# A change to a kernel

A Trainium2 kernel in raw Bass. Each change is traced through the code before it is run; then its result is given, and at the end why.

## The inputs

From the reference program:

~~~python
kernel_name = 'mk_xattn_ffn_d1_seqx_r4_74ba36'
~~~

The reference program's inputs, by name, type and shape:

~~~text
x: float32 [64, 128, 512]
ctx_512: float32 [64, 128, 128]
L0_xattn_Wc: float32 [512, 512]
L0_xattn_bc: float32 [512]
L0_ffn_w_gating: float32 [2, 512, 2048]
L0_ffn_w_linear: float32 [2048, 512]
~~~

## The kernel

This version passes the check below.

~~~python
from contextlib import ExitStack
import concourse.bass as bass
from concourse import mybir
F32 = mybir.dt.float32
F32R = mybir.dt.float32r
BF16 = mybir.dt.bfloat16
FP16 = mybir.dt.float16
FP8 = mybir.dt.float8e4
I32 = mybir.dt.int32
ALU = mybir.AluOpType
ACT = mybir.ActivationFunctionType
AX = mybir.AxisListType
P = 128
EPS = 1e-5
def build(nc, x, ctx_in, Wc, bc, w_gating, w_linear, out):
    NB, S, D = x.shape
    DK = ctx_in.shape[2]
    HD = 32
    G = DK // HD
    H = D // HD
    HG = H // G
    KR = 3 * HD
    SCALE = float(HD) ** -0.5
    HID = w_linear.shape[0]
    KC = D // P
    MC = HID // P
    RB = 4
    NQ = NB // RB
    GC = 2 * KC * HID
    assert (S, D, DK, G, HG, KC) == (P, 512, P, 4, 4, 4) and NB % 2 == 0 and NQ % 2 == 0
    x1_dram = nc.dram_tensor("x1_scratch", [NB, S, D], F32, kind="Internal").ap()
    es = ExitStack()
    with es:
        esW = ExitStack()
        esA = ExitStack()
        esB = ExitStack()
        def sb(name, shape, dt, stack=es):
            return stack.enter_context(nc.sbuf_tensor(name, shape, dt))
        def sem(name):
            return es.enter_context(nc.semaphore(name))
        wg_f32 = sb("wg_f32", [P, GC], F32)
        wg8 = sb("wg8", [P, 2, KC, HID], FP8)
        wl8 = sb("wl8", [P, MC, D], FP8)
        ident_f = sb("ident_f", [P, P], F32)
        ident_b = sb("ident_b", [P, P], BF16)
        neg_half = sb("neg_half", [P, RB], F32)
        wl_f32 = sb("wl_f32", [P, MC * D], F32, esW)
        x_t = [sb(f"x_t{i}", [P, D], F32, esA) for i in range(2)]
        xs = [sb(f"xs{i}", [P, H, 3, HD], FP16, esA) for i in range(2)]
        qT = [sb(f"qT{i}", [P, H * S], FP16, esA) for i in range(2)]
        ident_h = sb("ident_h", [P, P], FP16, esA)
        ones_f = sb("ones_f", [P, HD], F32, esA)
        bc_rows = sb("bc_rows", [P, D], F32, esA)
        wcT_hi = sb("wcT_hi", [P, KC, D], F32R, esA)
        wcT_lo = sb("wcT_lo", [P, KC, D], F32R, esA)
        ctx_t = [sb(f"ctx_t{i}", [P, DK], F32, esA) for i in range(2)]
        v_t = [sb(f"v_t{i}", [P, DK], F32, esA) for i in range(2)]
        xr_t = [sb(f"xr_t{i}", [P, D], F32, esA) for i in range(2)]
        stats = sb("stats", [P, 6], F32, esA)
        mv = [sb(f"mv{i}", [P, 2], F32, esA) for i in range(2)]
        var_eps = sb("var_eps", [P, 1], F32, esA)
        rstd = [sb(f"rstd{i}", [P, 1], F32, esA) for i in range(2)]
        amax = [sb(f"amax{i}", [P, 1], F32, esA) for i in range(2)]
        gmax = [sb(f"gmax{i}", [P, 1], F32, esA) for i in range(2)]
        gmax_pos = sb("gmax_pos", [P, 1], F32, esA)
        pow2 = [sb(f"pow2{i}", [P, 1], F32, esA) for i in range(2)]
        inv_pow2 = [sb(f"inv_pow2{i}", [P, 1], F32, esA) for i in range(2)]
        exp_scale = [sb(f"exp_scale{i}", [P, 1], F32, esA) for i in range(2)]
        xn = sb("xn", [P, D], F32, esA)
        ks = [sb(f"ks{i}", [P, G, 3, HD], FP16, esA) for i in range(2)]
        kT = [sb(f"kT{i}", [P, G * S], FP16, esA) for i in range(2)]
        negmax = [sb(f"negmax{i}", [P, H], FP16, esA) for i in range(2)]
        negmaxT = [sb(f"negmaxT{i}", [H, S], FP16, esA) for i in range(2)]
        probs = sb("probs", [P, G, HG, S], F32, esA)
        ln_den = sb("ln_den", [P, D], F32, esA)
        rcp0 = sb("rcp0", [P, D], F32, esA)
        den_rcp0 = sb("den_rcp0", [P, D], F32, esA)
        neg_rcp = sb("neg_rcp", [P, D], F32, esA)
        attn = sb("attn", [P, D], F32, esA)
        attn_hi = [sb(f"attn_hi{i}", [P, D], F32R, esA) for i in range(2)]
        attn_lo = [sb(f"attn_lo{i}", [P, D], F32R, esA) for i in range(2)]
        x1_t = [sb(f"x1_t{i}", [P, D], F32, esA) for i in range(2)]
        wc_f32 = probs[:, :, :, :].rearrange("p g j s -> p g (j s)")
        wcT_f32 = [xn, attn]
        esA.close()
        esW.close()
        x1b = [sb(f"x1b{i}", [P, RB, D], F32, esB) for i in range(2)]
        statsb = sb("statsb", [P, RB, 6], F32, esB)
        mvb = sb("mvb", [P, RB, 2], F32, esB)
        var_epsb = sb("var_epsb", [P, RB], F32, esB)
        rstdb = sb("rstdb", [P, RB], F32, esB)
        xq8 = sb("xq8", [P, RB, D], FP8, esB)
        xqb = sb("xqb", [P, RB, D], BF16, esB)
        xqT = sb("xqT", [P, KC, RB * S], BF16, esB)
        assert 4 * (2 * RB * D + RB * 10) + RB * D * 3 + KC * RB * S * 2 <= 4 * MC * D
        sb("spare", [P, 4 * MC * D - (4 * (2 * RB * D + RB * 10) + RB * D * 3 + KC * RB * S * 2)], FP8, esB)
        gate = [sb(f"gate{i}", [P, RB * S], BF16, esB) for i in range(2)]
        act8 = sb("act8", [P, MC, RB * S], FP8, esB)
        y16 = [sb(f"y16{i}", [P, D], BF16, esB) for i in range(2)]
        out_t = [sb(f"out_t{i}", [P, D], F32, esB) for i in range(2)]
        es.enter_context(esB)
        bank = [es.enter_context(nc.psum_tensor(f"bank{i}", [P, 512], F32)) for i in range(8)]
        max_bank = [bank[i] for i in (2, 0, 1, 2)]
        exp_bank = [bank[i] for i in (0, 1, 2, 0)]
        t_bank = [b[:, :].bitcast(FP16) for b in bank[3:5]]
        num_bank, den_bank, proj_bank = bank[5:8]
        tb_bank = [b[:, :].bitcast(BF16) for b in bank[3:5]]
        g_bank, f_bank, d_bank = bank[0:2], [bank[2], bank[5]], bank[6:8]
        c_pool, c_dve, wc_in, bc_in, wc_turned = map(sem, ("c_pool", "c_dve", "wc_in", "bc_in", "wc_turned"))
        wct_f, wct_hi, wct_lo = map(sem, ("wct_f", "wct_hi", "wct_lo"))
        x_in = [sem(f"x_in{i}") for i in range(2)]
        ctx_ld = [sem(f"ctx_ld{i}") for i in range(2)]
        v_in = [sem(f"v_in{i}") for i in range(2)]
        xr_in = [sem(f"xr_in{i}") for i in range(2)]
        x1_out = [sem(f"x1_out{i}") for i in range(2)]
        stats_done, mv_done, amax_done = map(sem, ("stats_done", "mv_done", "amax_done"))
        vareps_done, rstd_done, gmax_done = map(sem, ("vareps_done", "rstd_done", "gmax_done"))
        pos_done, pow2_done, inv_done, escale_done = map(sem, ("pos_done", "pow2_done", "inv_done", "escale_done"))
        xn_done, xshi_done, xslo_done = map(sem, ("xn_done", "xshi_done", "xslo_done"))
        kshi_done, kslo_done = map(sem, ("kshi_done", "kslo_done"))
        kt_done, kT_ready = map(sem, ("kt_done", "kT_ready"))
        qt_done, qT_ready = map(sem, ("qt_done", "qT_ready"))
        s1_done, max_done = map(sem, ("s1_done", "max_done"))
        s2_done, exp_done = map(sem, ("s2_done", "exp_done"))
        nt_done, nt_copied = map(sem, ("nt_done", "nt_copied"))
        neg_in = [sem(f"neg_in{i}") for i in range(2)]
        pv_done, ln_done, rcp0_done = map(sem, ("pv_done", "ln_done", "rcp0_done"))
        dr_done, rcp_done, attn_done = map(sem, ("dr_done", "rcp_done", "attn_done"))
        ahi_done, alo_done = map(sem, ("ahi_done", "alo_done"))
        proj_done, xrb_done, x1_done = map(sem, ("proj_done", "xrb_done", "x1_done"))
        w_in = [sem(f"w_in{i}") for i in range(2)]
        wl_done, wg_act, wg_dve = map(sem, ("wl_done", "wg_act", "wg_dve"))
        x1b_in = [sem(f"x1b_in{i}") for i in range(2)]
        b_stats, b_mv, b_vareps, b_rstd, b_xq8, b_xqb = map(
            sem, ("b_stats", "b_mv", "b_vareps", "b_rstd", "b_xq8", "b_xqb"))
        bt_done, bt_act, bt_dve = map(sem, ("bt_done", "bt_act", "bt_dve"))
        up_g, up_f, gelu_done, act_done = map(sem, ("up_g", "up_f", "gelu_done", "act_done"))
        down_done, y_done, o_done = map(sem, ("down_done", "y_done", "o_done"))
        o_out = [sem(f"o_out{i}") for i in range(2)]
        block = es.enter_context(nc.Block())
        LOOP_A = (3, (NB - 4) // 2)
        def phase_a(eng, step):
            for s in range(-3, 2 * LOOP_A[0]):
                step(s, s % 2, s, s)
            with eng.Fori(*LOOP_A) as i:
                for par in range(2):
                    step(2 * i + par, par, 2 * LOOP_A[0] + par, 2 * LOOP_A[1] - 2 + par)
            for s in range(2 * LOOP_A[1], NB):
                step(s, s % 2, s, s)
        def on(k, low, high):
            return low + k >= 0 and high + k < NB
        def twice(n, par):
            return (n - par) // 2 + 1 if isinstance(n, int) else None
        GP = 8
        def wg_f32_part(c):
            return wg_f32[:].rearrange("p (r f) -> p r f", f=HID)[:, :, c * HID // GP:(c + 1) * HID // GP]
        def wg8_part(c):
            return wg8[:].rearrange("p m c f -> p (m c) f")[:, :, c * HID // GP:(c + 1) * HID // GP]
        @block.sync
        def _(sp):
            sp.dma_start(x_t[0][:], x[0]).then_inc(x_in[0], 16)
            sp.dma_start(ctx_t[0][:], ctx_in[0]).then_inc(ctx_ld[0], 16)
            sp.dma_start(wc_f32, Wc.rearrange("(c p) f -> p c f", p=P)).then_inc(wc_in, 16)
            sp.dma_start(bc_rows[:], bc.rearrange("(a n) -> a n", a=1).broadcast_to([P, D])).then_inc(bc_in, 16)
            def step(s, par, low, high):
                if on(0, low, high):
                    if low >= 2:
                        sp.wait_ge(pv_done, s - 1)
                    sp.dma_start(v_t[par][:], ctx_in[s]).then_inc(v_in[par], 16)
                if on(-4, low, high):
                    sp.wait_ge(x1_done, s - 3)
                    sp.dma_start(x1_dram[s - 4], x1_t[par][:]).then_inc(x1_out[par], 16)
                if on(-2, low, high):
                    sp.dma_start(xr_t[par][:], x[s - 2]).then_inc(xr_in[par], 16)
                if on(4, low, high):
                    if low + 2 >= 0:
                        sp.wait_ge(xn_done, s + 3)
                    sp.dma_start(x_t[par][:], x[s + 4]).then_inc(x_in[par], 16)
                if on(0, low, high):
                    sp.wait_ge(nt_copied, s + 1)
                    sp.dma_start(qT[par][KR:KR + 1, :].rearrange("o (h t) -> o h t", h=H),
                                 negmaxT[par][:]).then_inc(neg_in[par], 16)
                if on(4, low, high):
                    if low + 2 >= 0:
                        sp.wait_ge(kslo_done, s + 3)
                    sp.dma_start(ctx_t[par][:], ctx_in[s + 4]).then_inc(ctx_ld[par], 16)
            wg_pieces = w_gating.rearrange("m (c p) f -> (m c) p f", p=P)
            wl_pieces = w_linear.rearrange("(i c p) f -> i p c f", c=2, p=P)
            assert 2 * KC == MC // 2 < LOOP_A[1] - LOOP_A[0]
            for s in range(-3, 2 * LOOP_A[0]):
                step(s, s % 2, s, s)
            with sp.Fori(LOOP_A[0], LOOP_A[0] + 2 * KC) as i:
                w = i - LOOP_A[0]
                step(2 * i, 0, 2 * LOOP_A[0], 2 * LOOP_A[0] + 4 * KC - 2)
                sp.dma_start(wg_f32[:, bass.ts(w, HID)], wg_pieces[w]).then_inc(w_in[0], 16)
                step(2 * i + 1, 1, 2 * LOOP_A[0] + 1, 2 * LOOP_A[0] + 4 * KC - 1)
                sp.dma_start(wl_f32[:, bass.ts(w, 2 * D)].rearrange("p (c f) -> p c f", c=2),
                             wl_pieces[w]).then_inc(w_in[1], 16)
            with sp.Fori(LOOP_A[0] + 2 * KC, LOOP_A[1]) as i:
                for par in range(2):
                    step(2 * i + par, par, 2 * LOOP_A[0] + 4 * KC + par, 2 * LOOP_A[1] - 2 + par)
            for s in range(2 * LOOP_A[1], NB):
                step(s, s % 2, s, s)
            def load_x1(q, slot):
                sp.dma_start(x1b[slot][:], x1_dram[bass.ts(q, RB)].rearrange("k p d -> p k d")).then_inc(x1b_in[slot], 16)
            sp.wait_ge(wl_done, 4)
            for i in range(2):
                sp.wait_ge(x1_out[i], 16 * RB // 2)
            load_x1(0, 0)
            for s in range(NB, NB + 4):
                step(s, s % 2, s, s)
            for i in range(2):
                sp.wait_ge(x1_out[i], 16 * (NB // 2))
            def step_b(q, par, low):
                if low >= 1:
                    sp.wait_ge(o_done, RB * q)
                if low < NQ - 1:
                    load_x1(q + 1, 1 - par)
                for k in range(RB):
                    sp.wait_ge(o_done, RB * q + k + 1)
                    sp.dma_start(out[RB * q + k], out_t[k % 2][:]).then_inc(o_out[k % 2], 16)
            step_b(0, 0, 0)
            with sp.Fori(0, (NQ - 2) // 2) as i:
                step_b(2 * i + 1, 1, 1)
                step_b(2 * i + 2, 0, 2)
            step_b(NQ - 1, 1, NQ - 1)
            for i in range(2):
                sp.wait_ge(o_out[i], 16 * (NB // 2))
        @block.gpsimd
        def _(pool):
            nc.gpsimd.memset(ident_f[:], 0.0).then_inc(c_pool, 1)
            nc.gpsimd.memset(neg_half[:], -0.5).then_inc(c_pool, 1)
            pool.wait_ge(c_pool, 2)
            nc.gpsimd.affine_select(out=ident_f[:], in_=ident_f[:], compare_op=ALU.not_equal, fill=1.0,
                                    base=0, pattern=[[-1, P]], channel_multiplier=1).then_inc(c_pool, 1)
            def step(s, par, low, high):
                if on(-3, low, high):
                    n, slot = s - 3, 1 - par
                    if low == 3:
                        pool.wait_ge(bc_in, 16)
                    pool.wait_ge(xr_in[slot], 16 * half(n, slot))
                    nc.gpsimd.tensor_tensor(xr_t[slot][:], xr_t[slot][:], bc_rows[:], ALU.add).then_inc(xrb_done, 1)
                if on(2, low, high):
                    n = s + 2
                    pool.wait_ge(xshi_done, n + 1)
                    nc.gpsimd.tensor_tensor(xs[par][:, :, 1, :], xn[:].rearrange("p (h d) -> p h d", h=H),
                                            xs[par][:, :, 0, :], ALU.subtract).then_inc(xslo_done, 1)
                if on(3, low, high):
                    n, to = s + 3, 1 - par
                    pool.wait_ge(mv_done, n + 1)
                    pool.nop(nofuse=True)
                    nc.gpsimd.tensor_scalar(var_eps[:], mv[to][:, 1:2], EPS, None, ALU.add).then_inc(vareps_done, 1)
                    pool.wait_ge(vareps_done, n + 1)
                    nc.gpsimd.tensor_tensor(rstd[to][:], var_eps[:], neg_half[:, 0:1], ALU.pow).then_inc(rstd_done, 1)
                    pool.wait_ge(amax_done, n + 1)
                    pool.nop(nofuse=True)
                    nc.gpsimd.partition_all_reduce(gmax[to][:], amax[to][:], P,
                                                   bass.bass_isa.ReduceOp.max).then_inc(gmax_done, 1)
                if on(-2, low, high):
                    n = s - 2
                    pool.wait_ge(ahi_done, n + 1)
                    nc.gpsimd.tensor_tensor(attn_lo[par][:], attn[:], attn_hi[par][:].bitcast(F32),
                                            ALU.subtract).then_inc(alo_done, 1)
            phase_a(pool, step)
            def rstd_b(q):
                pool.wait_ge(b_mv, RB * (q + 1))
                pool.nop(nofuse=True)
                nc.gpsimd.tensor_scalar(var_epsb[:], mvb[:, :, 1], EPS, None, ALU.add).then_inc(b_vareps, 1)
                pool.wait_ge(b_vareps, q + 1)
                nc.gpsimd.tensor_tensor(rstdb[:], var_epsb[:], neg_half[:], ALU.pow).then_inc(b_rstd, 1)
            rstd_b(0)
            for s in range(NB, NB + 3):
                step(s, s % 2, s, s)
            with pool.Fori(1, NQ) as q:
                rstd_b(q)
        @block.scalar
        def _(act):
            nc.scalar.preload_act_table_set("natural_log_exp_and_others")
            def exps(n, slot, groups):
                for g in groups:
                    if g == 0:
                        act.wait_ge(escale_done, n + 1)
                    act.wait_ge(s2_done, G * n + g + 1)
                    nc.scalar.activation(probs[:, g].rearrange("p j s -> p (j s)"),
                                         exp_bank[g][:], ACT.Exp,
                                         scale=exp_scale[slot][:]).then_inc(exp_done, 1)
            def queries_copied(n, to, low, h):
                act.wait_ge(qt_done, 2 * n + h + 1)
                if low >= 1 and h == 0:
                    act.wait_ge(s2_done, G * n - G)
                nc.scalar.activation(qT[to][0:KR, h * 1024:(h + 1) * 1024],
                                     t_bank[(to + 1 + h) % 2][0:KR, :], ACT.Copy).then_inc(qT_ready, 1)
            def step(s, par, low, high):
                back = on(-1, low, high)
                if back:
                    exps(s - 1, 1 - par, (0, 1))
                if on(2, low, high):
                    n = s + 2
                    act.wait_ge(xn_done, n + 1)
                    if low >= 0:
                        act.wait_ge(qt_done, 2 * n - 2)
                    nc.scalar.activation(xs[par][:, :, 0::2, :],
                                         xn[:].rearrange("p (h d) -> p h d", h=H).unsqueeze(2)
                                         .broadcast_to([P, H, 2, HD]), ACT.Copy).then_inc(xshi_done, 1)
                if back:
                    exps(s - 1, 1 - par, (2,))
                if on(2, low, high):
                    n = s + 2
                    act.wait_ge(inv_done, n + 1)
                    if low >= 0:
                        act.wait_ge(kt_done, n - 1)
                    nc.scalar.activation(ks[par][:, :, 0:2, :],
                                         ctx_t[par][:].rearrange("p (g d) -> p g d", g=G).unsqueeze(2)
                                         .broadcast_to([P, G, 2, HD]),
                                         ACT.Copy, scale=inv_pow2[par][:]).then_inc(kshi_done, 1)
                if back:
                    exps(s - 1, 1 - par, (3,))
                if on(1, low, high):
                    queries_copied(s + 1, 1 - par, low, 0)
                if on(-2, low, high):
                    n = s - 2
                    act.wait_ge(attn_done, n + 1)
                    if low >= 4:
                        act.wait_ge(proj_done, n - 1)
                    nc.scalar.activation(attn_hi[par][:], attn[:], ACT.Copy).then_inc(ahi_done, 1)
                if on(1, low, high):
                    queries_copied(s + 1, 1 - par, low, 1)
                if back:
                    n = s - 1
                    act.wait_ge(pv_done, n + 1)
                    nc.scalar.activation(ln_den[:], den_bank[:], ACT.Ln).then_inc(ln_done, 1)
                    act.wait_ge(ln_done, n + 1)
                    if low >= 2:
                        act.wait_ge(rcp_done, n)
                    nc.scalar.activation(rcp0[:], ln_den[:], ACT.Exp, scale=-1.0).then_inc(rcp0_done, 1)
                if NB - 4 <= low < NB - 1:
                    if low == NB - 4:
                        act.wait_ge(w_in[1], 16 * MC // 2)
                    for c in {NB - 4: (0,), NB - 3: (1,), NB - 2: (2, 3)}[low]:
                        nc.scalar.activation(wl8[:, 4 * c:4 * c + 4, :],
                                             wl_f32[:, c * 2048:(c + 1) * 2048].rearrange("p (c f) -> p c f", c=4),
                                             ACT.Copy, saturate=False).then_inc(wl_done, 1)
            phase_a(act, step)
            def gating_to_fp8(c):
                nc.scalar.activation(wg8_part(c), wg_f32_part(c), ACT.Copy, saturate=False).then_inc(wg_act, 1)
            def cast_b(q):
                act.wait_ge(b_xq8, RB * (q + 1))
                act.nop(nofuse=True)
                nc.scalar.activation(xqb[:], xq8[:], ACT.Copy).then_inc(b_xqb, 1)
            def turned_b(q):
                act.wait_ge(bt_done, 2 * q + 1)
                nc.scalar.activation(xqT[:, 0:2, :].rearrange("p c t -> p (c t)"), tb_bank[0][:], ACT.Copy).then_inc(bt_act, 1)
            def step_b(q, low):
                for m in range(MC):
                    act.wait_ge(up_g, MC * q + m + 1)
                    if low >= 1 or m >= 2:
                        act.wait_ge(act_done, MC * q + m - 1)
                    nc.scalar.activation(gate[m % 2][:], g_bank[m % 2][:], ACT.Gelu_apprx_tanh).then_inc(gelu_done, 1)
                    if low == 0 and m in (3, 7):
                        gating_to_fp8((m + 5) // 2)
                    if m == 12 and low < NQ - 1:
                        cast_b(q + 1)
                if low < NQ - 1:
                    turned_b(q + 1)
                for k in range(RB):
                    act.wait_ge(down_done, RB * q + k + 1)
                    if low >= 1 or k >= 2:
                        act.wait_ge(o_done, RB * q + k - 1)
                    nc.scalar.activation(y16[k % 2][:], d_bank[k % 2][:], ACT.Copy).then_inc(y_done, 1)
            act.wait_ge(w_in[0], 16 * 2 * KC)
            gating_to_fp8(0)
            cast_b(0)
            step(NB, 0, NB, NB)
            turned_b(0)
            step(NB + 1, 1, NB + 1, NB + 1)
            gating_to_fp8(2)
            step_b(0, 0)
            with act.Fori(1, NQ - 1) as q:
                step_b(q, 1)
            step_b(NQ - 1, NQ - 1)
        @block.tensor
        def _(pe):
            pe.wait_ge(c_pool, 3)
            pe.wait_ge(wc_in, 16)
            for c in range(KC):
                for r in range(KC):
                    mm = nc.tensor.transpose(bank[c][:, r * P:(r + 1) * P], wc_f32[:, r, c * P:(c + 1) * P], ident_f[:])
                mm.then_inc(wc_turned, 1)
            pe.wait_ge(c_dve, 5)
            def scores_for_max(s, par, low, g):
                if g == 0:
                    if low == 0:
                        pe.wait_ge(wct_f, KC)
                    pe.wait_ge(kT_ready, s + 1)
                    pe.wait_ge(qT_ready, 2 * s + 1)
                    if low >= 1:
                        pe.wait_ge(max_done, G * s)
                if g == 2:
                    pe.wait_ge(qT_ready, 2 * s + 2)
                if g >= 1 and low >= 1:
                    pe.wait_ge(exp_done, G * s - G + g)
                elif g == 3:
                    pe.wait_ge(max_done, 1)
                for j in range(HG):
                    h = g * HG + j
                    mm = nc.tensor.matmul(max_bank[g][:, j * S:(j + 1) * S], qT[par][0:KR, h * S:(h + 1) * S],
                                          kT[par][0:KR, g * S:(g + 1) * S], start=True, stop=True)
                mm.then_inc(s1_done, 1)
            def scores_for_exp(n, slot, low, high, g):
                if g == 0:
                    pe.wait_ge(neg_in[slot], 16 * half(n, slot))
                    if low >= 2:
                        pe.wait_ge(exp_done, G * n)
                later = on(0, low, high)
                if g == 0 and low == 1:
                    pe.wait_ge(max_done, 2)
                if g == 1:
                    pe.wait_ge(max_done, G * n + 3)
                if g == 2:
                    pe.wait_ge(max_done, G * n + (G + 1 if later else G))
                if g == 3:
                    if later:
                        pe.wait_ge(max_done, G * n + G + 2)
                    else:
                        pe.wait_ge(exp_done, G * n + 1)
                nc.tensor.matmul(exp_bank[g][:], kT[slot][0:KR + 1, g * S:(g + 1) * S],
                                 qT[slot][0:KR + 1, g * HG * S:(g + 1) * HG * S],
                                 start=True, stop=True).then_inc(s2_done, 1)
            def values(n, was, low, g):
                if g == 0:
                    pe.wait_ge(v_in[was], 16 * half(n, was))
                    if low >= 2:
                        pe.wait_ge(attn_done, n)
                pe.wait_ge(exp_done, G * n + g + 1)
                for j in range(HG):
                    nc.tensor.matmul(num_bank[j * HD:(j + 1) * HD, g * S:(g + 1) * S],
                                     v_t[was][:, g * HD:(g + 1) * HD], probs[:, g, j, :], start=True, stop=True)
            def queries_turned(to, h2):
                for h in range(8):
                    mm = nc.tensor.transpose(t_bank[(to + 1 + h2) % 2][0:KR, h * S:(h + 1) * S],
                                             xs[to][:, 8 * h2 + h].rearrange("p a d -> p (a d)"), ident_h[:])
                mm.then_inc(qt_done, 1)
            def projection(n, par, low, term):
                if term == 0:
                    pe.wait_ge(ahi_done, n + 1)
                    if low == 2:
                        pe.wait_ge(wct_lo, KC)
                    else:
                        pe.wait_ge(x1_done, n)
                if term == 2:
                    pe.wait_ge(alo_done, n + 1)
                a = (attn_hi, attn_hi, attn_lo)[term][par]
                w = (wcT_hi, wcT_lo, wcT_hi)[term]
                for c in range(KC):
                    mm = nc.tensor.matmul(proj_bank[:], a[:, c * S:(c + 1) * S], w[:, c, :],
                                          start=(term == 0 and c == 0), stop=(term == 2 and c == KC - 1))
                if term == 2:
                    mm.then_inc(proj_done, 1)
            def step(s, par, low, high):
                here, back, ahead = on(0, low, high), on(-1, low, high), on(1, low, high)
                was = to = 1 - par
                if back:
                    scores_for_exp(s - 1, was, low, high, 0)
                    scores_for_exp(s - 1, was, low, high, 1)
                if here:
                    scores_for_max(s, par, low, 0)
                if on(-3, low, high):
                    projection(s - 3, was, low, 1)
                if here:
                    scores_for_max(s, par, low, 1)
                    scores_for_max(s, par, low, 2)
                if back:
                    scores_for_exp(s - 1, was, low, high, 2)
                if on(-3, low, high):
                    projection(s - 3, was, low, 2)
                if back:
                    scores_for_exp(s - 1, was, low, high, 3)
                if here:
                    scores_for_max(s, par, low, 3)
                if ahead:
                    n = s + 1
                    pe.wait_ge(kslo_done, n + 1)
                    if low >= 0:
                        pe.wait_ge(qT_ready, 2 * n - 1)
                    elif low == -1:
                        pe.wait_ge(wct_f, KC)
                    for g in range(G):
                        mm = nc.tensor.transpose(t_bank[to][0:KR, g * S:(g + 1) * S],
                                                 ks[to][:, g].rearrange("p a d -> p (a d)"), ident_h[:])
                    mm.then_inc(kt_done, 1)
                    pe.wait_ge(xslo_done, n + 1)
                    if low >= 0:
                        pe.wait_ge(qT_ready, 2 * n)
                    queries_turned(to, 0)
                if back:
                    for g in range(3):
                        values(s - 1, was, low, g)
                if here:
                    pe.wait_ge(max_done, G * s + G)
                    pe.wait_ge(qT_ready, 2 * s + 1)
                    nc.tensor.transpose(t_bank[to][0:H, G * S:(G + 1) * S], negmax[par][:],
                                        ident_h[:]).then_inc(nt_done, 1)
                if back:
                    values(s - 1, was, low, 3)
                if ahead:
                    pe.wait_ge(kT_ready, s + 2)
                    if low >= 0:
                        pe.wait_ge(nt_copied, s + 1)
                    queries_turned(to, 1)
                if back:
                    if low >= 2:
                        pe.wait_ge(dr_done, s - 1)
                    for j in range(HG):
                        mm = nc.tensor.matmul(den_bank[j * HD:(j + 1) * HD, :], ones_f[:], probs[:, :, j, :],
                                              start=True, stop=True)
                    mm.then_inc(pv_done, 1)
                if on(-2, low, high):
                    projection(s - 2, par, low, 0)
            phase_a(pe, step)
            def turn_b(q, low):
                pe.wait_ge(b_xqb, q + 1)
                if low == 0:
                    pe.wait_ge(qT_ready, 2 * NB)
                    pe.wait_ge(kT_ready, NB)
                    pe.wait_ge(nt_copied, NB)
                else:
                    pe.wait_ge(bt_act, q)
                    pe.wait_ge(bt_dve, q)
                for u in range(2):
                    for c in range(2):
                        for k in range(RB):
                            f = 2 * u + c
                            mm = nc.tensor.transpose(tb_bank[u][:, (c * RB + k) * S:(c * RB + k + 1) * S],
                                                     xqb[:, k, f * P:(f + 1) * P], ident_b[:])
                    mm.then_inc(bt_done, 1)
            def up(q, low, m):
                for mat, (b, done) in enumerate(((g_bank, up_g), (f_bank, up_f))):
                    if low == 0:
                        if m == 0 and mat == 0:
                            pe.wait_ge(exp_done, G * NB)
                        if m == 1 and mat == 1:
                            pe.wait_ge(attn_done, NB)
                        if m % 4 == 0:
                            pe.wait_ge(wg_act, m // 4 + 1)
                        if m % 4 == 2:
                            pe.wait_ge(wg_dve, m // 4 + 1)
                    if low >= 1 or m >= 2:
                        if mat == 0:
                            pe.wait_ge(gelu_done, MC * q + m - 1)
                        else:
                            pe.wait_ge(act_done, MC * q + m - 1)
                    pe.nop(nofuse=True)
                    for c in range(KC):
                        mm = nc.tensor.matmul(b[m % 2][:], wg8[:, mat, c, m * P:(m + 1) * P], xqT[:, c, :],
                                              start=(c == 0), stop=(c == KC - 1))
                    mm.then_inc(done, 1)
            def down(q, low, k):
                if low == 0 and k == 0:
                    pe.wait_ge(wl_done, 4)
                    pe.wait_ge(x1_done, NB)
                if low >= 1 or k >= 2:
                    pe.wait_ge(y_done, RB * q + k - 1)
                for m in range(MC):
                    if k == 0:
                        pe.wait_ge(act_done, MC * q + m + 1)
                    if k == 0 or m == 0:
                        pe.nop(nofuse=True)
                    mm = nc.tensor.matmul(d_bank[k % 2][:], act8[:, m, k * S:(k + 1) * S], wl8[:, m, :],
                                          start=(m == 0), stop=(m == MC - 1))
                mm.then_inc(down_done, 1)
            def step_b(q, low):
                pe.wait_ge(bt_act, q + 1)
                pe.wait_ge(bt_dve, q + 1)
                for m in range(MC):
                    up(q, low, m)
                    if low == 0 and m == 1:
                        for term in range(3):
                            projection(NB - 1, 1, NB + 1, term)
                if low < NQ - 1:
                    turn_b(q + 1, 1)
                for k in range(RB):
                    down(q, low, k)
            step(NB, 0, NB, NB)
            turn_b(0, 0)
            for term in (1, 2):
                projection(NB - 2, 0, NB + 1, term)
            step_b(0, 0)
            with pe.Fori(1, NQ - 1) as q:
                step_b(q, 1)
            step_b(NQ - 1, NQ - 1)
        @block.vector
        def _(dve):
            nc.vector.memset(ones_f[:], 1.0).then_inc(c_dve, 1)
            for i in range(2):
                nc.vector.memset(kT[i][KR:KR + 1, :], 1.0).then_inc(c_dve, 1)
            dve.wait_ge(c_pool, 3)
            nc.vector.tensor_copy(ident_h[:], ident_f[:]).then_inc(c_dve, 1)
            nc.vector.tensor_copy(ident_b[:], ident_f[:]).then_inc(c_dve, 1)
            def turn_wc():
                for c in range(KC):
                    dve.wait_ge(wc_turned, c + 1)
                    if c >= 2:
                        dve.wait_ge(wct_lo, c - 1)
                    f = wcT_f32[c % 2]
                    nc.vector.tensor_copy(f[:], bank[c][:]).then_inc(wct_f, 1)
                    dve.wait_ge(wct_f, c + 1)
                    nc.vector.tensor_copy(wcT_hi[:, c, :], f[:]).then_inc(wct_hi, 1)
                    dve.wait_ge(wct_hi, c + 1)
                    nc.vector.tensor_tensor(wcT_lo[:, c, :], f[:], wcT_hi[:, c, :].bitcast(F32),
                                            ALU.subtract).then_inc(wct_lo, 1)
                dve.wait_ge(wct_lo, KC)
            turn_wc()
            def maximum(s, par, g):
                dve.wait_ge(s1_done, G * s + g + 1)
                nc.vector.tensor_reduce(negmax[par][:, g * HG:(g + 1) * HG],
                                        max_bank[g][:].rearrange("p (j t) -> p j t", j=HG),
                                        AX.X, ALU.max, negate=True).then_inc(max_done, 1)
            def step(s, par, low, high):
                here, div, ahead, far = (on(k, low, high) for k in (0, -2, 1, 3))
                to = 1 - par
                if div:
                    dve.wait_ge(rcp0_done, s - 1)
                    nc.vector.tensor_tensor(den_rcp0[:], den_bank[:], rcp0[:], ALU.mult).then_inc(dr_done, 1)
                if here:
                    maximum(s, par, 0)
                    maximum(s, par, 1)
                if div:
                    dve.wait_ge(dr_done, s - 1)
                    nc.vector.scalar_tensor_tensor(out=neg_rcp[:], in0=den_rcp0[:], scalar=2.0, in1=rcp0[:],
                                                   op0=ALU.subtract, op1=ALU.mult).then_inc(rcp_done, 1)
                    dve.wait_ge(rcp_done, s - 1)
                    if low >= 3:
                        dve.wait_ge(alo_done, s - 2)
                    nc.vector.scalar_tensor_tensor(out=attn[:], in0=num_bank[:], scalar=-1.0, in1=neg_rcp[:],
                                                   op0=ALU.mult, op1=ALU.mult).then_inc(attn_done, 1)
                if here:
                    maximum(s, par, 2)
                    maximum(s, par, 3)
                    dve.wait_ge(nt_done, s + 1)
                    if low >= 2:
                        dve.wait_ge(neg_in[par], 16 * (half(s, par) - 1))
                    nc.vector.tensor_copy(negmaxT[par][:], t_bank[to][0:H, G * S:(G + 1) * S]).then_inc(nt_copied, 1)
                if ahead:
                    n = s + 1
                    dve.wait_ge(kt_done, n + 1)
                    if low >= 1:
                        dve.wait_ge(s2_done, G * s)
                    nc.vector.tensor_copy(kT[to][0:KR, :], t_bank[to][0:KR, 0:G * S]).then_inc(kT_ready, 1)
                    if low >= 1:
                        dve.wait_ge(exp_done, G * s)
                    nc.vector.tensor_scalar(exp_scale[to][:], pow2[to][:], SCALE, None, ALU.mult).then_inc(escale_done, 1)
                if far:
                    n = s + 3
                    dve.wait_ge(x_in[to], 16 * half(n, to))
                    nc.vector.bn_stats(stats[:], x_t[to][:]).then_inc(stats_done, 1)
                if on(-3, low, high):
                    n = s - 3
                    dve.wait_ge(proj_done, n + 1)
                    dve.wait_ge(xrb_done, n + 1)
                    if low >= 5:
                        dve.wait_ge(x1_out[to], 16 * (half(n, to) - 1))
                    nc.vector.tensor_tensor(x1_t[to][:], proj_bank[:], xr_t[to][:], ALU.add).then_inc(x1_done, 1)
                if far:
                    n = s + 3
                    dve.wait_ge(stats_done, n + 1)
                    dve.nop(nofuse=True)
                    nc.vector.bn_aggr(mv[to][:], stats[:]).then_inc(mv_done, 1)
                    dve.wait_ge(ctx_ld[to], 16 * half(n, to))
                    nc.vector.tensor_reduce(amax[to][:], ctx_t[to][:], AX.X, ALU.max,
                                            apply_absolute_value=True).then_inc(amax_done, 1)
                if on(2, low, high):
                    n = s + 2
                    dve.wait_ge(kshi_done, n + 1)
                    nc.vector.scalar_tensor_tensor(out=ks[par][:, :, 2, :],
                                                   in0=ctx_t[par][:].rearrange("p (g d) -> p g d", g=G),
                                                   scalar=inv_pow2[par][:], in1=ks[par][:, :, 0, :],
                                                   op0=ALU.mult, op1=ALU.subtract).then_inc(kslo_done, 1)
                if far:
                    n = s + 3
                    dve.wait_ge(gmax_done, n + 1)
                    nc.vector.tensor_scalar(gmax_pos[:], gmax[to][:], 2.0 ** -100, None, ALU.max).then_inc(pos_done, 1)
                    dve.wait_ge(rstd_done, n + 1)
                    if low + 3 >= 1:
                        dve.wait_ge(xslo_done, n)
                    nc.vector.tensor_scalar(xn[:], x_t[to][:], mv[to][:, 0:1], rstd[to][:],
                                            ALU.subtract, ALU.mult).then_inc(xn_done, 1)
                    dve.wait_ge(pos_done, n + 1)
                    nc.vector.tensor_scalar(pow2[to][:].bitcast(I32), gmax_pos[:].bitcast(I32), 0x7F800000, None,
                                            ALU.bitwise_and).then_inc(pow2_done, 1)
                    dve.wait_ge(pow2_done, n + 1)
                    nc.vector.reciprocal(inv_pow2[to][:], pow2[to][:]).then_inc(inv_done, 1)
            phase_a(dve, step)
            def gating_to_fp8(c):
                nc.vector.tensor_copy(wg8_part(c), wg_f32_part(c), saturate=False).then_inc(wg_dve, 1)
            def stats_b(q, slot, low, k):
                if k == 0:
                    dve.wait_ge(x1b_in[slot], 16 * half(q, slot))
                nc.vector.bn_stats(statsb[:, k, :], x1b[slot][:, k, :]).then_inc(b_stats, 1)
                dve.wait_ge(b_stats, RB * q + k + 1)
                dve.nop(nofuse=True)
                nc.vector.bn_aggr(mvb[:, k, :], statsb[:, k, :]).then_inc(b_mv, 1)
            def quant_b(q, slot, low):
                dve.wait_ge(b_rstd, q + 1)
                if low >= 1:
                    dve.wait_ge(b_xqb, q)
                dve.nop(nofuse=True)
                for k in range(RB):
                    nc.vector.tensor_scalar(xq8[:, k, :], x1b[slot][:, k, :], mvb[:, k, 0:1], rstdb[:, k:k + 1],
                                            ALU.subtract, ALU.mult, saturate=False).then_inc(b_xq8, 1)
            def turned_b(q):
                dve.wait_ge(bt_done, 2 * q + 2)
                nc.vector.tensor_copy(xqT[:, 2:4, :].rearrange("p c t -> p (c t)"), tb_bank[1][:]).then_inc(bt_dve, 1)
            def step_b(q, par, low):
                for m in range(MC):
                    dve.wait_ge(up_f, MC * q + m + 1)
                    dve.wait_ge(gelu_done, MC * q + m + 1)
                    if m == 0 and low >= 1:
                        dve.wait_ge(down_done, RB * q)
                    dve.nop(nofuse=True)
                    nc.vector.tensor_tensor(act8[:, m, :], f_bank[m % 2][:], gate[m % 2][:], ALU.mult,
                                            saturate=False).then_inc(act_done, 1)
                    if low == 0 and m == 1:
                        step(NB + 2, 0, NB + 2, NB + 2)
                    if low == 0 and m in (2, 6, 10):
                        gating_to_fp8(m // 2 + 2)
                    if low < NQ - 1:
                        if m in (3, 4, 5, 6):
                            stats_b(q + 1, 1 - par, 1, m - 3)
                        if m == 9:
                            quant_b(q + 1, 1 - par, 1)
                if low < NQ - 1:
                    turned_b(q + 1)
                for k in range(RB):
                    dve.wait_ge(y_done, RB * q + k + 1)
                    if low >= 1 or k >= 2:
                        dve.wait_ge(o_out[k % 2], 32 * q + 16 * (k // 2))
                    nc.vector.tensor_tensor(out_t[k % 2][:], x1b[par][:, k, :], y16[k % 2][:], ALU.add).then_inc(o_done, 1)
            for k in range(RB):
                stats_b(0, 0, 0, k)
            quant_b(0, 0, 0)
            step(NB, 0, NB, NB)
            dve.wait_ge(w_in[0], 16 * 2 * KC)
            gating_to_fp8(1)
            turned_b(0)
            step(NB + 1, 1, NB + 1, NB + 1)
            step_b(0, 0, 0)
            with dve.Fori(0, (NQ - 2) // 2) as i:
                step_b(2 * i + 1, 1, 1)
                step_b(2 * i + 2, 0, 2)
            step_b(NQ - 1, 1, NQ - 1)
def half(n, par):
    return (n - par) // 2 + 1
_INS = ["x", "ctx_512", "L0_xattn_Wc", "L0_xattn_bc", "L0_ffn_w_gating", "L0_ffn_w_linear"]
def kernel(**inputs):
    import numpy as np
    import concourse.bacc as bacc
    from concourse.bass_utils import run_bass_kernel_spmd
    nc = bacc.Bacc("TRN2", target_bir_lowering=False, num_devices=1)
    arrays, args = {}, []
    for name in _INS:
        a = np.ascontiguousarray(inputs[name])
        arrays[f"in_{name}"] = a
        args.append(nc.dram_tensor(f"in_{name}", a.shape, mybir.dt.from_np(a.dtype), kind="ExternalInput").ap())
    out = nc.dram_tensor("out", inputs["x"].shape, F32, kind="ExternalOutput").ap()
    build(nc, *args, out)
    r = run_bass_kernel_spmd(nc, [arrays], core_ids=[0])
    return r.results[0]["out"]
~~~

## The check

Each version is built for the chip and then run in the instruction-level simulator with its race detector on. The run must end, and the outputs must be finite and agree with the reference within bounds. A version can fail by a data race, a semaphore race, a deadlock, NaN or inf, wrong values, a read of memory that it has not written, or a refusal by the build. The simulator fills memory that was never written with NaN and refuses most reads of bytes that still belong to an earlier tile. The race detector takes semaphore waits and drains, with what follows from them, as order. Queue order serves between TensorE's matmuls and transposes, except in the row-tile case below; on another engine it does not order a compute instruction's write after an earlier compute instruction's read, whatever the distance. It also counts as data races, when nothing orders them, two engines on one PSUM bank and 32-partition quadrant, reads included; two matmuls from different row tiles of one tiling mode into one bank and quadrant; and two Pool instructions in which different Q7 cores both read or both write the same 16 partitions, the cores being counted from each operand's start partition. A wait on an engine's compute instruction covers its earlier compute instructions. Most reads of SBUF or PSUM bytes last written under another tensor's name are refused, padding included.

## Change 1, to the kernel above

~~~diff
--- before.py
+++ after.py
@@ -315,14 +315,14 @@
                                          ACT.Copy, scale=inv_pow2[par][:]).then_inc(kshi_done, 1)
                 if back:
                     exps(s - 1, 1 - par, (3,))
-                if on(1, low, high):
-                    queries_copied(s + 1, 1 - par, low, 0)
                 if on(-2, low, high):
                     n = s - 2
                     act.wait_ge(attn_done, n + 1)
                     if low >= 4:
                         act.wait_ge(proj_done, n - 1)
                     nc.scalar.activation(attn_hi[par][:], attn[:], ACT.Copy).then_inc(ahi_done, 1)
+                if on(1, low, high):
+                    queries_copied(s + 1, 1 - par, low, 0)
                 if on(1, low, high):
                     queries_copied(s + 1, 1 - par, low, 1)
                 if back:
@@ -459,11 +459,11 @@
             def step(s, par, low, high):
                 here, back, ahead = on(0, low, high), on(-1, low, high), on(1, low, high)
                 was = to = 1 - par
+                if here:
+                    scores_for_max(s, par, low, 0)
                 if back:
                     scores_for_exp(s - 1, was, low, high, 0)
                     scores_for_exp(s - 1, was, low, high, 1)
-                if here:
-                    scores_for_max(s, par, low, 0)
                 if on(-3, low, high):
                     projection(s - 3, was, low, 1)
                 if here:
@@ -618,12 +618,21 @@
             def step(s, par, low, high):
                 here, div, ahead, far = (on(k, low, high) for k in (0, -2, 1, 3))
                 to = 1 - par
+                if far:
+                    n = s + 3
+                    dve.wait_ge(x_in[to], 16 * half(n, to))
+                    nc.vector.bn_stats(stats[:], x_t[to][:]).then_inc(stats_done, 1)
                 if div:
                     dve.wait_ge(rcp0_done, s - 1)
                     nc.vector.tensor_tensor(den_rcp0[:], den_bank[:], rcp0[:], ALU.mult).then_inc(dr_done, 1)
                 if here:
                     maximum(s, par, 0)
                     maximum(s, par, 1)
+                if far:
+                    n = s + 3
+                    dve.wait_ge(stats_done, n + 1)
+                    dve.nop(nofuse=True)
+                    nc.vector.bn_aggr(mv[to][:], stats[:]).then_inc(mv_done, 1)
                 if div:
                     dve.wait_ge(dr_done, s - 1)
                     nc.vector.scalar_tensor_tensor(out=neg_rcp[:], in0=den_rcp0[:], scalar=2.0, in1=rcp0[:],
@@ -636,10 +645,6 @@
                 if here:
                     maximum(s, par, 2)
                     maximum(s, par, 3)
-                    dve.wait_ge(nt_done, s + 1)
-                    if low >= 2:
-                        dve.wait_ge(neg_in[par], 16 * (half(s, par) - 1))
-                    nc.vector.tensor_copy(negmaxT[par][:], t_bank[to][0:H, G * S:(G + 1) * S]).then_inc(nt_copied, 1)
                 if ahead:
                     n = s + 1
                     dve.wait_ge(kt_done, n + 1)
@@ -651,8 +656,14 @@
                     nc.vector.tensor_scalar(exp_scale[to][:], pow2[to][:], SCALE, None, ALU.mult).then_inc(escale_done, 1)
                 if far:
                     n = s + 3
-                    dve.wait_ge(x_in[to], 16 * half(n, to))
-                    nc.vector.bn_stats(stats[:], x_t[to][:]).then_inc(stats_done, 1)
+                    dve.wait_ge(ctx_ld[to], 16 * half(n, to))
+                    nc.vector.tensor_reduce(amax[to][:], ctx_t[to][:], AX.X, ALU.max,
+                                            apply_absolute_value=True).then_inc(amax_done, 1)
+                if here:
+                    dve.wait_ge(nt_done, s + 1)
+                    if low >= 2:
+                        dve.wait_ge(neg_in[par], 16 * (half(s, par) - 1))
+                    nc.vector.tensor_copy(negmaxT[par][:], t_bank[to][0:H, G * S:(G + 1) * S]).then_inc(nt_copied, 1)
                 if on(-3, low, high):
                     n = s - 3
                     dve.wait_ge(proj_done, n + 1)
@@ -660,14 +671,6 @@
                     if low >= 5:
                         dve.wait_ge(x1_out[to], 16 * (half(n, to) - 1))
                     nc.vector.tensor_tensor(x1_t[to][:], proj_bank[:], xr_t[to][:], ALU.add).then_inc(x1_done, 1)
-                if far:
-                    n = s + 3
-                    dve.wait_ge(stats_done, n + 1)
-                    dve.nop(nofuse=True)
-                    nc.vector.bn_aggr(mv[to][:], stats[:]).then_inc(mv_done, 1)
-                    dve.wait_ge(ctx_ld[to], 16 * half(n, to))
-                    nc.vector.tensor_reduce(amax[to][:], ctx_t[to][:], AX.X, ALU.max,
-                                            apply_absolute_value=True).then_inc(amax_done, 1)
                 if on(2, low, high):
                     n = s + 2
                     dve.wait_ge(kshi_done, n + 1)
~~~

### Trace

1. Hunks in order.
   - ACT `step`: `queries_copied(s+1, 1-par, low, 0)` moves after the `attn_hi` copy (t_bank, qT, qT_ready, ahi_done).
   - PE `step`: `scores_for_max(s, par, low, 0)` moves ahead of `scores_for_exp(s-1)` groups 0 and 1 (banks 2, 0, 1).
   - DVE: `bn_stats` moves to the top of the step (stats, x_in).
   - DVE: `bn_aggr` moves after maxima 0 and 1 (mv, mv_done).
   - DVE: the `negmaxT` copy leaves its place before the kT copy, taking the waits on nt_done and neg_in with it.
   - DVE: `amax` moves after `exp_scale`, and the `negmaxT` copy now follows it.
   - DVE: the old `bn_aggr` and `amax` block goes.

2. ACT hunk: can the later copy close a cycle? At s=5, `attn_hi` waits attn_done 4, from DVE step 5. That needs rcp0_done 4 (ACT step 4), maxima 20 and 21, and alo_done 3 (Pool step 4). PE max group 1 needs exp_done 17, which ACT issued earlier in step 5. None of these needs qT_ready 13, the moved increment. The s2_done wait in `h == 0` still precedes the h=1 copy, so qT[to] keeps its guard.

3. PE hunk: is bank 2 free for group 0 at s=5? `pe.wait_ge(max_done, G * s)` means 20, so DVE has read group 3 of s=4 from bank 2. That group 3 matmul had itself waited exp_done 15, past the ACT read of exp group 2 for n=3 in bank 2. For s=0, `wct_f` KC covers the weight banks; for s=1, max_done 4. Bank 2 is safe.

4. Do exp groups 0 and 1 still find banks 0 and 1 free? At s=5, n=4, neg_in follows nt_copied 5, hence all maxima of s=4, and `exp_done` 16 covers exp group 3 of n=3. Groups 2 and 3 wait max_done 21 and 22, which follow from max groups 0 and 1, already issued. Max group 0 needs kT_ready 6 and qT_ready 11, both from step 4. No cycle appears.

5. `stats`: does `bn_stats` at the top overwrite bytes that the last `bn_aggr` still reads? The last step ended with `dve.wait_ge(gmax_done, n + 1)`, and Pool raised that after waiting mv_done of that aggregate. The write is ordered. x_in for s+3 comes from SP step s-1, after xn_done s+2 from DVE step s-2. `mv[to]` was read by xn two steps back, and the stats_done wait covers earlier DVE work.

6. The `negmaxT` move. In the old order DVE waited `nt_done, s + 1` before the kT copy, so PE's negmax transpose was finished before DVE read that bank. The new order is maxima 2 and 3, then
   `nc.vector.tensor_copy(kT[to][0:KR, :], t_bank[to][0:KR, 0:G * S])`, then `exp_scale`, `amax`, and only then the nt_done wait.

7. What orders the kT copy against the transpose
   `nc.tensor.transpose(t_bank[to][0:H, G * S:(G + 1) * S], negmax[par][:], ident_h[:])`?
   Take s=0, par=0, to=1: both name t_bank[1], bank 4. The copy reads partitions 0..95, fp16 columns 0..511. The transpose writes partitions 0..15, columns 512..639. Columns are disjoint, but bank and quadrant 0 are shared.

8. Waits at s=0. The copy waits kt_done 2, raised by PE before the transpose; s2_done applies only from low 1. The transpose waits max_done 4 and qT_ready 1. DVE raises max_done 4 just before the copy, so this does not cover it. PE's wait `kT_ready, s + 2` stands after the transpose, before `queries_turned(to, 1)`. Neither access waits for the other.

9. A middle trip, s=5: the copy waits kt_done 7 and s2_done 20, both from PE work ahead of the transpose. The transpose waits max_done 24 and qT_ready 11. It remains unordered on each trip up to s=NB-2. At NB-1 `ahead` is false and only the transpose is left.

10. Do disjoint columns excuse it? The Trainium skill's PSUM page says TensorE writing and VectorE reading one bank and 32-partition quadrant together collide even at disjoint columns. The check counts that as a data race too.

11. Remaining deadlock question: PE's `queries_turned(to, 1)` waits nt_copied s+1, now behind `amax`, which waits ctx_ld for s+3. SP loaded that in step s-1 after nt_copied s and kslo_done s+2, both from DVE step s-1. exp_done 4s depends on groups issued earlier on PE. It closes without a cycle.

12. Weighing: buffer reuse and progress hold; the lost nt_done order before the kT copy leaves a bank conflict on bank 4 from s=0. No other fault was found ahead of it. The forecast is a data race.

Verdict before the run: it fails with a data race (chance of passing: 4 in 100).

### Result

The version failed with a data race.

~~~text
PsumBankConflict: PSUM bank conflict (core 0): PE WRITE(bank4) and the earlier DVE READ(bank4) both use PSUM bank 4, partitions 0-31, and nothing orders them: the earlier instruction is DVE instruction #49 and engine PE is only synchronized with DVE instructions through #48.
Prior Instruction I-3840 : DVE TensorCopy wait:S[kt_done]>=2 out=[dt.float16@kT1_set:[[512, 96], [1, 512]]] in=[dt.float16@bank4_set:[[1024, 96], [1, 512]]]  update:S[kT_ready]++1
Current Instruction I-1459 :  PE Matmult wait:S[qT_ready]>=1 out=[dt.float16@bank4_set+512:[[1024, 16], [1, 128]]] in=[dt.float16@ident_h_set:[[128, 128], [1, 128]], dt.float16@negmax0_set:[[16, 128], [1, 16]]] start_tensor_calc=True stop_tensor_calc=True is_transpose=True tile_size=(128, 32) tile_position=(0, 0)  update:S[nt_done]++1
~~~

## Trying a fix

Step 8 found this fault: the earlier DVE READ is I-3840, the `kT[1]` copy behind kt_done 2; the PE WRITE is I-1459, the `negmax[0]` transpose raising nt_done. Both use bank4, partitions 0-31. A repair must restore only the nt_done wait's place; the `negmaxT` copy may stay late.

~~~diff
--- before.py
+++ after.py
@@ -646,4 +646,5 @@
                     maximum(s, par, 2)
                     maximum(s, par, 3)
+                    dve.wait_ge(nt_done, s + 1)
                 if ahead:
                     n = s + 1
@@ -661,5 +662,4 @@
                                             apply_absolute_value=True).then_inc(amax_done, 1)
                 if here:
-                    dve.wait_ge(nt_done, s + 1)
                     if low >= 2:
                         dve.wait_ge(neg_in[par], 16 * (half(s, par) - 1))
~~~

The transpose now finishes before DVE reads bank 4 for `kT`, and the later `negmaxT` copy inherits that order. PE reaches the transpose without this step's `kT` copy: its `kT_ready, s + 2` wait stands after it, so no cycle appears. `queries_turned(to, 1)` still waits for both DVE reads. The remaining risk is a fault hidden in the other hunks; `amax` still stands between `exp_scale` and the `pow2` write and orders them through gmax_done. Chance of passing: 92 in 100.

The patched version passed the check.

The run confirms that the order restored for bank 4, and for bank 3 at odd s, suffices in the simulator; the patched version was not run on a chip. The wait's old place is one remedy and not a necessary one: by the code, PE's `kT_ready, s + 2` wait set ahead of the transpose would also order the two accesses, but that was not run. It cures the fault: the transpose finishes before the `kT` copy starts. It gives up the overlap of `kT`, `exp_scale` and `amax` with that transpose, while the `negmaxT` copy stays late. The other hunks passed only together, so none is proven alone.

## Why change 1 failed

In the passing kernel `dve.wait_ge(nt_done, s + 1)`, placed for the `negmaxT` copy, also held back the kT copy until PE's transpose had finished. The Trainium skill's PSUM page gives the rule: a collision goes by bank and 32-partition quadrant, even at disjoint columns. By that page two such accesses that overlap on a chip raise an error, and the colliding read mostly returns wrong data, near the edge of the overlap even without the error; this was not run on a chip.

The trace in hindsight. The forecast was right. Steps 6 to 8 decided it, and they hold: the lost nt_done order, the shared bank and quadrant, and waits that fall short of the copy. The result shows s=0 only; the middle trip in step 9 follows from the code, and the run stopped before it. The patched version keeps the reordering of scores, `bn_stats`, `bn_aggr`, `amax` and the query copy, and its pass supports steps 2 to 5 in the simulator. It also keeps the `nt_copied, s + 1` wait behind `amax`, so the pass supports step 11 as well, with the nt_done wait now earlier.

To carry over. When a copy and its wait move later on a queue, check whether an access they used to precede relied on that wait, and compare the PSUM accesses of two engines by bank and 32-partition quadrant even where their columns are disjoint.
